# A change to a kernel

A Trainium2 kernel in raw Bass. Each change is traced through the code before it is run; then its result is given, and at the end why.

## The inputs

The reference program's inputs, by name, type and shape:

~~~text
x: float32 [64, 256, 256]
adj: float32 [256, 256]
L0_gnn_W1: float32 [256, 512]
L0_gnn_W2: float32 [512, 1024]
L0_gnn_W3: float32 [1024, 256]
L1_gnn_W1: float32 [256, 128]
L1_gnn_b1: float32 [128]
L1_gnn_W2: float32 [128, 256]
L1_gnn_b2: float32 [256]
~~~

## The kernel

This version passes the check below. Parts that the changes do not touch are left out, as marked.

~~~python
from contextlib import ExitStack
import concourse.bass as bass
from concourse import mybir
F32 = mybir.dt.float32
ALU = mybir.AluOpType
ACT = mybir.ActivationFunctionType
AX = mybir.AxisListType
P = 128
N = 256
NB = N // P
LAST = N - 2
C0 = 16
# ... lines 13 to 15 left out
ROUNDS_OF = 16
# ... lines 17 to 26 left out
def gnn_spectral_kernel(nc, x, adj, g_w1, g_w2, g_w3, s_w1, s_b1, s_w2, s_b2, out):
    B = x.shape[0]
    F = x.shape[2]
# ... lines 30 to 32 left out
    FB, H1B, H2B = F // P, H1 // P, H2 // P
# ... lines 34 to 37 left out
    with ExitStack() as ctx:
# ... lines 39 to 54 left out
        w2 = sb("w2", [P, H1B, H2])
# ... lines 56 to 101 left out
        step = sb("step", [P, 1])
# ... lines 103 to 132 left out
        U = sb("U", [P, NB, N])
        UT = sb("UT", [P, NB, N])
        xl = sb("xl", [P, 2, NB, F])
        xres = sb("xr", [P, 2, NB, F])
        xin = sb("xin", [P, SLOTS2, NB, F])
# ... lines 138 to 140 left out
        aggT = sb("aggT", [P, 2, FB, N])
        hid = sb("hid", [P, 2, NB, H1])
        agg2T = sb("agg2T", [P, 2, H1B, N])
        hid2T = sb("hid2T", [P, 2, H2B, N])
        g3 = sb("g3", [P, 2, NB, F])
        res = sb("res", [P, 2, NB, F])
# ... lines 147 to 158 left out
        ring = ps[4:8]
        p2 = [ps[0:4], ps[4:8]]
        load_adj, load_w = sem("load_adj"), sem("load_w")
# ... lines 162 to 175 left out
        ln_sum, ln_mean, ln_sq, ln_p, h_ready = sem("ln_sum"), sem("ln_mean"), sem("ln_sq"), sem("ln_p"), sem("h_ready")
# ... lines 177 to 179 left out
        unit, evac, x1_ready, x1_saved = sem("unit"), sem("evac"), sem("x1_ready"), sem("x1_saved")
# ... lines 181 to 184 left out
        sums_ready, turn_s, added, fin = sem("sums_ready"), sem("turn_s"), sem("added"), sem("fin")
        s_out, fin_ready, shifted, stored = sem("s_out"), sem("fin_ready"), sem("shifted"), sem("stored")
        LN_AT = (1, 5)
        FROM_ONE = (v_saved, house_v, sturm_v, vec_v, evac, x1_ready, fin_ready)
        primer = sb("primer", [P, len(FROM_ONE)])
        block = ctx.enter_context(nc.Block())
        def blocks(k0):
# ... lines 192 to 224 stand in the diff
            return hid2T[:, j, 4 * half + d:4 * half + d + 2, :]
        def moving_sum(n):
            return hid2_block(*{1: ("C22", 1), 2: ("C22", 0), 3: ("C21", 0), 4: ("C21", 1)}[n])
        def kept(p, half):
            if p in ("P2", "P7", "P3", "P4"):
                return hid2_block({"P2": "C11", "P7": "C22", "P3": "C12", "P4": "C21"}[p], half)
            whole = lambda t: t[:, :, :, :].rearrange("p a b n -> p a (b n)")
            return {"P1": (h2T[:, 0, :, :], h2T[:, 1, :, :]), "P6": (whole(proj), whole(spec)),
                    "P5": (backT[:, :, :], h2[:, 3, :, :])}[p][half]
        S_TURNS = [(n, half) for half in range(2) for n in (1, 2, 3, 4)]
        ADDS = [(name, half) for name in ("U2", "C11", "U4", "U3", "C22", "C12", "C21") for half in range(2)]
        LAST_OF = {"U2": "P6", "C11": "P2", "U4": "P5", "U3": "P7", "C22": "P7", "C12": "P3", "C21": "P4"}
# ... lines 237 to 257 stand in the diff
                for place in range(2):
                    for i, m in slot[place]:
# ... lines 260 to 281 stand in the diff
                    fins[name, half] = free + 0.2
                    summed[-1] = min(summed[-1], limit[name])
            where = turned + summed
            where = [min(where[n:]) for n in range(len(where))]
# ... lines 286 to 292 stand in the diff
                latest = max(latest, fins[name, half])
                events[min(int((latest + 0.4) // tau), limit[name])].append((latest, "fin", n))
# ... lines 295 to 300 stand in the diff
            for dst, src in ((w1, g_w1), (w2, g_w2), (w3, g_w3), (v1, s_w1)):
                sp.dma_start(dst[:, :, :], src.rearrange("(b p) n -> p b n", p=P)).then_inc(load_w, 16)
            sp.dma_start(v2[:, :], s_w2).then_inc(load_w, 16)
            sp.dma_start(c1[:, :], s_b1.rearrange("(p o) -> p o", o=1)).then_inc(load_w, 16)
            sp.dma_start(c2[:, :], s_b2.rearrange("(o n) -> o n", o=1).to_broadcast([P, F])).then_inc(load_w, 16)
            def load(dst, sems, pair):
                for j in range(2):
                    sp.dma_start(dst[:, j, :, :], xrows[bass.ds(2 * pair + j, 1), :, :, :]
                                 .rearrange("o p b f -> p (o b) f")).then_inc(sems[j], 16)
            def save_pair(pair):
                sp.wait_ge(x1_ready, 2 * pair + 3)
# ... lines 312 to 314 left out
                sp.wait_ge(x1_saved, 32 * pair + 32)
            load(xl, load_xl, 0)
            load(xres, load_xr, 0)
            sp.wait_ge(h_ready, 2)
            load(xl, load_xl, 1)
            with sp.Fori(0, PAIRS - 2) as t:
                sp.wait_ge(h_ready, 2 * t + 4)
# ... lines 322 to 324 left out
            def load_one(b, slot):
                sp.dma_start(xin[:, slot, :, :], x1rows[bass.ds(b, 1), :, :, :]
                             .rearrange("o p b f -> p (o b) f")).then_inc(load_x1[slot], 16)
            def store_one(b, slot):
                sp.wait_ge(fin_ready, b + 2)
                sp.dma_start(outrows[bass.ds(b, 1), :, :, :].rearrange("o p b f -> p (o b) f"),
                             xin[:, slot, :, :]).then_inc(stored, 16)
                sp.wait_ge(stored, 16 * b + 16)
            for b in range(SLOTS2 // 2):
# ... lines 334 to 340 stand in the diff
            with sp.Fori(0, B // SLOTS2 - 1) as t:
# ... lines 342 to 347 left out
        def _(pool):
# ... lines 349 to 353 left out
            pool.memset(V[:, :, :], 0.0).then_inc(consts, 1)
# ... lines 355 to 361 stand in the diff
            pool.affine_select(out=below[:, :, :], in_=below[:, :, :], compare_op=ALU.is_gt, fill=0.0, base=0,
# ... lines 363 to 374 left out
            def ln_minus_mean(pair, j):
                st = stat[:, j, :, :]
                n = 2 * pair + j
                pool.wait_ge(ln_sum, n + 1)
                pool.tensor_tensor(st[:, 1, :], st[:, 0, :], coef[:, 0, :], ALU.mult).then_inc(ln_mean, 1)
            def ln_scale(pair, j):
                st = stat[:, j, :, :]
                n = 2 * pair + j
                pool.wait_ge(ln_sq, n + 1)
                pool.tensor_tensor(st[:, 3, :], st[:, 2, :], coef[:, 1, :], ALU.mult).then_inc(ln_p, 1)
                pool.wait_ge(ln_p, 4 * n + 1)
                pool.tensor_tensor(st[:, 3, :], st[:, 3, :], coef[:, 2, :], ALU.add).then_inc(ln_p, 1)
                pool.wait_ge(ln_p, 4 * n + 2)
# ... lines 388 to 396 stand in the diff
                a, b, op = {1: (lower[0], lower[1], ALU.add), 2: (weight_sum(half, 1), upper[0], ALU.subtract),
                            3: (upper[0], lower[0], ALU.subtract), 4: (upper[1], weight_sum(half, 2), ALU.subtract)}[n]
                if n > 1:
                    pool.wait_ge(sums_ready, 4 * half + n - 1)
                pool.tensor_tensor(weight_sum(half, n), a, b, op).then_inc(sums_ready, 1)
# ... lines 402 to 410 stand in the diff
                p1, u2, p5 = kept("P1", half), kept("P6", half), kept("P5", half)
                c11, c12, c21, c22 = (hid2_block(c, half) for c in ("C11", "C12", "C21", "C22"))
# ... lines 413 to 434 stand in the diff
                            ln_scale(t + 1, LN_AT.index(s - 2))
                        for kind, n in pool_turns[s]:
                            if kind == "T":
# ... lines 438 to 445 stand in the diff
            pool.wait_ge(halved, 1)
# ... lines 447 to 462 left out
            def strassen_sums(pair, more):
                for n in range(1, 5):
                    sum_of_moving(pair, n)
                for n in range(len(ADDS)):
                    if more and n % 4 == 0 and n < 8:
                        ln_minus_mean(pair + 1, n // 4)
                    if more and n % 4 == 2 and n < 8:
                        ln_scale(pair + 1, n // 4)
# ... lines 471 to 478 stand in the diff
                pool.wait_ge(ln2_v, 4 * NB * pair + 4 * NB)
# ... lines 480 to 485 left out
                pool.tensor_tensor(rs[:, s, 3, :], rs[:, s, 2, :], coef[:, 3, :], ALU.mult).then_inc(ln2_p, 1)
# ... lines 487 to 494 stand in the diff
        @block.scalar
        def _(act):
            act.wait_ge(deg_ready, 1)
            act.activation(small[:, 3, :], small[:, 2, :], ACT.Sqrt).then_inc(deg_root, 1)
            def step_root(k, c0):
                act.wait_ge(house_v, HOUSE * k + 2)
                act.activation(squares[:, c0:N], xr[:, c0:N], ACT.Square, accum_out=root_s[:, 0:1]).then_inc(sq, 1)
                act.wait_ge(sq, k + 1)
                act.activation(root_s[:, 1:2], root_s[:, 0:1], ACT.Sqrt, bias=tiny[:, 0:1]).then_inc(root, 1)
# ... lines 504 to 514 left out
            def ln_apply(pair, j):
                act.wait_ge(ln_p, 4 * (2 * pair + j) + 4)
                for b in range(NB):
                    ins = act.activation(h[:, j, b, :], xl[:, j, b, :], ACT.Relu,
                                         bias=stat[:, j, 5, b:b + 1], scale=stat[:, j, 4, b:b + 1])
                ins.then_inc(h_ready, 1)
            LN = (ln_sums, ln_squares, ln_apply)
            def evacuate(pair, i):
# ... lines 523 to 561 stand in the diff
            act.activation(gramV[:, :, :].rearrange("p a n -> p (a n)"), ps[3][:, 0:2 * P], ACT.Copy)
            act.activation(VT[:, :, :].rearrange("p a n -> p (a n)"), ps[2][:, 0:3 * P],
                           ACT.Copy).then_inc(gram_saved, 1)
            def save_join(n):
                act.wait_ge(t_made, n + 1)
                if n < 2 * TREE and n % 2 == 0:
                    ins = act.activation(Gn[:, :, :].rearrange("p a n -> p (a n)"), ps[0][:, 0:2 * P],
                                         ACT.Copy, scale=-1.0)
                elif n < 2 * TREE:
                    ins = act.activation(Tt[:, :, :, :].rearrange("p o a n -> p (o a n)"), ps[1][:, :], ACT.Copy)
                elif n == 2 * TREE:
                    ins = act.activation(Rn[:, :], ps[0][:, 0:N], ACT.Copy, scale=-1.0)
# ... lines 574 to 577 left out
                elif n == 2 * TREE + 3:
                    ins = act.activation(Xn[:, :], ps[0][:, N:2 * N], ACT.Copy, scale=-1.0)
                else:
                    ins = act.activation(QT[:, 1, :], ps[1][:, 0:N], ACT.Copy)
                ins.then_inc(t_saved, 1)
            def normalise(pair, slot):
                for j in range(2):
                    act.wait_ge(ln2_p, 4 * (2 * pair + j) + 4)
                    for r in range(NB):
                        ins = act.activation(h2[:, (slot + j) % 4, r, :], xin[:, slot + j, r, :], ACT.Relu,
                                             bias=rs[:, j, 3, r:r + 1], scale=rs[:, j, 1, r:r + 1])
                    ins.then_inc(h2_ready, 1)
# ... lines 590 to 606 stand in the diff
            pair_body(FIRST_ROUND, True, True)
            with act.Fori(FIRST_ROUND + 1, PAIRS - 2) as t:
# ... lines 609 to 611 left out
            pair_body(PAIRS - 2, True)
            pair_body(PAIRS - 1, False)
            def save_turned(pair):
                for j in range(2):
                    act.wait_ge(turned, 2 * pair + j + 1)
                    act.activation(h2T[:, j, :, :].rearrange("p a n -> p (a n)"), p2[j][0][:, :],
                                   ACT.Copy).then_inc(turned_saved, 1)
            def save_back(pair):
                for j in range(2):
                    act.wait_ge(back, 2 * pair + j + 1)
                    act.activation(backT[:, j, :], p2[j][2][:, 0:N], ACT.Copy).then_inc(back_saved, 1)
# ... lines 623 to 636 left out
        def _(dve):
# ... lines 638 to 675 left out
            def householder(k, c0, bl):
                b0, here, rest = bl[0], k + 1, slice(k + 1, N)
                def done(i):
                    dve.wait_ge(house_v, HOUSE * k + i + 1)
                def at(ins, n=1):
# ... lines 681 to 694 left out
                for b in bl:
                    ins = dve.scalar_tensor_tensor(prods[:, b, rest], A[:, b, rest], 1.0, xr[:, rest],
# ... lines 697 to 773 left out
            def sturm_counts(pts, W):
                size = ROUNDS_OF * 2 * W
# ... lines 776 to 778 left out
                def at(ins):
# ... lines 780 to 782 left out
                def minus_points(g):
                    i, n = ROUNDS_OF * g, ROUNDS_OF if g < TWO_WAY else 1
                    for d, diag in ((0, Db[:, i:i + n]), (1, Db[:, N - n - i:N - i][:, ::-1])):
                        ins = dve.tensor_tensor(piv[g % 2][:, 0:n, d, :],
# ... lines 787 to 946 left out
            for level in range(LEVELS, -1, -1):
                nodes = 2 ** level
                size = N // nodes
# ... lines 950 to 979 left out
            def statistics(j, slot, turn):
                dve.wait_ge(load_x1[slot], 16 * turn + 16)
                for r in range(NB):
                    dve.bn_stats(bn[:, j, r, :], xin[:, slot, r, :]).then_inc(ln2_v, 1)
# ... lines 984 to 1000 left out
            dve.tensor_copy(flat(U), ps[1][:, :]).then_inc(u_saved, 1)
            dve.tensor_copy(flat(UT), ps[2][:, :]).then_inc(u_saved, 1)
# ... lines 1003 to 1018 left out
            def add_shift(j, slot):
                dve.tensor_tensor(xin[:, slot, :, :], xin[:, slot, :, :], shift[:, :, :], ALU.add).then_inc(shifted, 1)
            def add_x1(pair, j, slot):
                dve.wait_ge(s_out, 2 * pair + j + 1)
                dve.wait_ge(shifted, 2 * pair + j + 1)
                dve.tensor_tensor(xin[:, slot, :, :], p2[j][3][:, :].rearrange("p (a n) -> p a n", a=NB),
                                  xin[:, slot, :, :], ALU.add).then_inc(fin_ready, 1)
            def body(pair, q, more, turn):
# ... lines 1027 to 1030 left out
                if more:
                    after = (q + 2) % (SLOTS2 // 2)
# ... lines 1033 to 1052 left out
        def _(pe):
# ... lines 1054 to 1060 left out
            def row(dst, col, bl):
                for b in bl:
                    ins = pe.transpose(dst[:, P * b:P * b + P], col(b).to_broadcast([P, P]), ident[:, 0, 0:P])
                return ins
            pe.wait_ge(dis_ready, 1)
# ... lines 1066 to 1073 stand in the diff
                    return sum([group(half[f], [(h[:, j, b, P * f:P * f + P], weightT[:, b, :]) for b in range(NB)])
                                for f in range(FB)], [])
                if stage == "hid":
                    return group(bank[:, :], [(aggT[:, j, f, P * q:P * q + P], w1[:, f, :]) for f in range(FB)])
# ... lines 1078 to 1085 stand in the diff
                    b11, b12, b21, b22 = (agg2T[:, c, 2 * k:2 * k + 2, :] for k in range(2) for c in range(2))
                    left, right = {"P1": (w2_block(j, 0, 0), b11), "P2": (w2_block(j, 0, 1), b21),
                                   "P3": (weight_sum(j, 4), b22), "P4": (w2_block(j, 1, 1), moving_sum(4)),
                                   "P5": (weight_sum(j, 1), moving_sum(1)), "P6": (weight_sum(j, 2), moving_sum(2)),
                                   "P7": (weight_sum(j, 3), moving_sum(3))}[stage]
                    return sum([group(half[c], [(left[:, d, P * c:P * c + P], right[:, d, :]) for d in range(2)])
# ... lines 1092 to 1124 stand in the diff
            def step_q(k, bl):
                pe.wait_ge(q_ready, k + 1)
                row(p_q, lambda b: qcol[:, b:b + 1], bl).then_inc(qrow, 1)
            pe.wait_ge(load_w, 16 * 7)
# ... lines 1129 to 1144 stand in the diff
            pe.wait_ge(diag_ready, 1)
# ... lines 1146 to 1154 left out
            for n, (b, a) in enumerate(((0, 0), (1, 0), (1, 1))):
# ... lines 1156 to 1162 stand in the diff
                ins = pe.transpose(ps[c // 4][:, P * (c % 4):P * (c % 4) + P], cnt0[:, c:c + 1].to_broadcast([P, P]),
# ... lines 1164 to 1195 left out
            def second_rows(_):
                pe.wait_ge(t_saved, 2 * TREE + 2)
                pe.matmul(ps[0][:, 0:N], V[:, 1, P:2 * P], QT[:, 1, :], start=True, stop=True).then_inc(t_made, 1)
            def second_solved(_):
                pe.wait_ge(t_saved, 2 * TREE + 3)
                pe.matmul(ps[0][:, N:2 * N], Tt[:, 0, 1, :], M2[:, :], start=True, stop=True).then_inc(t_made, 1)
            def second_applied(_):
                pe.wait_ge(t_saved, 2 * TREE + 4)
                pe.matmul(ps[1][:, 0:N], eye, QT[:, 1, :], start=True, stop=False)
# ... lines 1205 to 1217 stand in the diff
                    for b in range(NB):
# ... lines 1219 to 1242 left out
            def eigenvectors(_):
# ... lines 1244 to 1247 left out
                pe.transpose(ps[3][:, 0:P], c1[:, 0:1].to_broadcast([P, P]), ident[:, 0, 0:P]).then_inc(bias_rows, 1)
# ... lines 1249 to 1262 stand in the diff
                return ins
# ... lines 1264 to 1270 stand in the diff
                            ins = pe.transpose(p2[j][0][:, N * f + P * r:N * f + P * r + P],
                                               h2[:, 2 * s + j, r, P * f:P * f + P], ident[:, 0, 0:P])
                    ins.then_inc(turned, 1)
            def second(pair, s, more):
                for j in range(2):
                    pe.wait_ge(turned_saved, 2 * pair + j + 1)
                    run(sum([group(p2[j][1][:, HS * r:HS * r + HS],
                                   [(h2T[:, j, f, P * r:P * r + P], v1[:, f, :]) for f in range(FB)])
                             for r in range(NB)], [])).then_inc(projected, 1)
                for j in range(2):
                    pe.wait_ge(proj_saved, 2 * pair + j + 1)
                    run(sum([group(p2[j][1][:, HS * (NB + m):HS * (NB + m) + HS],
# ... lines 1283 to 1286 left out
                for j in range(2):
                    pe.wait_ge(spec_saved, 2 * pair + j + 1)
                    run(group(p2[j][2][:, 0:N],
                              [(spec[:, j, m, :], UT[:, m, :]) for m in range(NB)])).then_inc(back, 1)
# ... lines 1291 to 1304 left out
def kernel(**inputs):
# ... lines 1306 to 1311 left out
    for name in _INS:
        a = _np.ascontiguousarray(inputs[name])
        arrays[f"in_{name}_dram"] = a
        args.append(nc.dram_tensor(f"in_{name}_dram", a.shape, _mybir.dt.from_np(a.dtype), kind="ExternalInput").ap())
    for i, (shape, dtype) in enumerate(_OUTS):
        dt = _mybir.dt.from_np(_np.dtype(dtype))
        args.append(nc.dram_tensor(f"out_{i}_dram", shape, dt, kind="ExternalOutput").ap())
# ... lines 1319 to 1321 left out
~~~

## The check

Each version is built for the chip and then run in the instruction-level simulator with its race detector on. The run must end, and the outputs must be finite and agree with the reference within bounds. A version can fail by a data race, a semaphore race, a deadlock, NaN or inf, wrong values, a read of memory that it has not written, or a refusal by the build. The simulator fills memory that was never written with NaN and refuses most reads of bytes that still belong to an earlier tile. The race detector takes semaphore waits and drains, with what follows from them, as order. Queue order serves between TensorE's matmuls and transposes, except in the row-tile case below; on another engine it does not order a compute instruction's write after an earlier compute instruction's read, whatever the distance. It also counts as data races, when nothing orders them, two engines on one PSUM bank and 32-partition quadrant, reads included; two matmuls from different row tiles of one tiling mode into one bank and quadrant; and two Pool instructions in which different Q7 cores both read or both write the same 16 partitions, the cores being counted from each operand's start partition. A wait on an engine's compute instruction covers its earlier compute instructions. Most reads of SBUF or PSUM bytes last written under another tensor's name are refused, padding included.

## Change 1, to the kernel above

~~~diff
--- before.py
+++ after.py
@@ -192,33 +192,54 @@
             return range(1 if k0 + 1 >= P else 0, NB)
         def columns(k0):
             return max(k0, P) if k0 + 1 >= P else k0
-        GROUPS = [(0, 1, 11, 0.54), (1, 4, 11, 0.54), (4, 6, 12, 0.54), (6, 8, 12, 0.54), (8, 10, 12, 0.54),
-                  (10, 11, 12, 0.54), (11, 14, 12, 0.54), (14, 17, 12, 0.54), (17, 19, 13, 0.54), (19, 21, 14, 0.54)]
+        GROUPS = [(0, 2, 11, 0.54), (2, 4, 11, 0.54), (4, 6, 12, 0.54), (6, 8, 12, 0.54), (8, 10, 12, 0.54),
+                  (10, 11, 12, 0.54), (11, 14, 14, 0.54), (14, 17, 14, 0.54), (17, 20, 14, 0.54)]
         WITH_STEPS = GROUPS[-1][1]
         FIRST_STEP = [sum((b - a) * n for a, b, n, _ in GROUPS[:g]) for g in range(len(GROUPS))]
         TAIL = range(FIRST_STEP[-1] + (GROUPS[-1][1] - GROUPS[-1][0]) * GROUPS[-1][2], LAST)
         PAIRS = B // 2
         REFINE_AT, REFINE_EVERY, TURN_AT, VECTORS_AT = 14, 4, 54, 58
         FIRST_ROUND = WITH_STEPS + 2
-        PRODUCTS = [(p, half) for p in ("P1", "P6", "P2", "P5", "P7", "P3", "P4") for half in range(2)]
-        UNITS = [("agg", j, 0) for j in range(2)] + [("hid", j, q) for j in range(2) for q in range(NB)]
-        UNITS += [("agg2", j, q) for q in range(H1B // 2) for j in range(2)]
-        UNITS += [(p, half, 0) for p, half in PRODUCTS]
-        UNITS += [(st, j, 0) for st in ("g3", "res") for j in (1, 0)]
+        UNITS = [(s, j, q) for s, parts in
+                 (("agg", 1), ("hid", NB), ("agg2", H1B // 2), ("hid2", H2B // 2), ("g3", 1), ("res", 1))
+                 for j in range(2) for q in range(parts)]
         NU = len(UNITS)
         AT = {n: i for i, n in enumerate(UNITS)}
-        PRIMED = 4
-        FIRST_P = AT["P1", 0, 0]
-        SIZE = {"g3": 16}
-        PARTS = {"g3": 4}
-        FRAGS = [(i, p, PARTS.get(st, 1)) for i, (st, _, _) in enumerate(UNITS) for p in range(PARTS.get(st, 1))]
-        WORK = [(i, m, 2 if st == "hid" else 1) for i, (st, _, _) in enumerate(UNITS)
-                for m in range(2 if st == "hid" else SIZE.get(st, 4))]
+        SIZE = {"agg": 4, "hid": 4, "agg2": 4, "hid2": 8, "g3": 16, "res": 4}
+        PARTS = {"agg": 1, "hid": 1, "agg2": 1, "hid2": 2, "g3": 4, "res": 1}
+        WORK = [(i, m, SIZE[st] // (2 if st == "hid" else SIZE[st])) for i, (st, _, _) in enumerate(UNITS)
+                for m in range(2 if st == "hid" else SIZE[st])]
+        SEVEN_FROM = 11
+        PRODUCTS = [(p, half) for p in ("P1", "P6", "P2", "P5", "P7", "P3", "P4") for half in range(2)]
+        UNITS7 = [("agg", j, 0) for j in range(2)] + [("hid", j, q) for j in range(2) for q in range(NB)]
+        UNITS7 += [("agg2", j, q) for q in range(H1B // 2) for j in range(2)]
+        UNITS7 += [(p, half, 0) for p, half in PRODUCTS]
+        UNITS7 += [(st, j, 0) for st in ("g3", "res") for j in (1, 0)]
+        NU7 = len(UNITS7)
+        AT7 = {n: i for i, n in enumerate(UNITS7)}
+        FIRST_P = AT7["P1", 0, 0]
+        SIZE7 = {"g3": 16}
+        FRAGS7 = [(i, p, 4 if st == "g3" else 1) for i, (st, _, _) in enumerate(UNITS7)
+                  for p in range(4 if st == "g3" else 1)]
+        WORK7 = [(i, m, 2 if st == "hid" else 1) for i, (st, _, _) in enumerate(UNITS7)
+                 for m in range(2 if st == "hid" else SIZE7.get(st, 4))]
+        def seven(first):
+            return first >= SEVEN_FROM
+        def done7(pair):
+            return NU7 * pair - (NU7 - NU) * SEVEN_FROM
+        def beside(steps, share, work):
+            filled = [([], []) for _ in range(steps)]
+            total, done = sum(size for _, _, size in work), 0
+            for i, m, size in work:
+                step, place = divmod(done * steps / total, 1)
+                filled[int(step)][int(place >= share)].append((i, m))
+                done += size
+            return filled
         def w2_block(half, out, k):
             c = (2 * half + out) * N
             return w2[:, 2 * k:2 * k + 2, c:c + N]
         def weight_sum(half, n):
-            return {1: xin[:, 4 + half, :, :], 2: xin[:, 6 + half, :, :], 3: w2_block(half, 1, 0),
+            return {1: xin[:, 4 + half, :, :], 2: xin[:, 6 + half, :, :], 3: (U, UT)[half][:, :, :],
                     4: (adj_sb, adjT)[half][:, :, :]}[n]
         def hid2_block(name, half):
             j, d = {"C11": (0, 0), "C21": (0, 2), "C22": (1, 2), "C12": (1, 0)}[name]
@@ -237,21 +258,12 @@
         FINS = [(name, half) for name in ("C11", "C22", "C12", "C21") for half in range(2)]
         ADD_AT = {a: n for n, a in enumerate(ADDS)}
         FIN_AT = {a: n for n, a in enumerate(FINS)}
-        def beside(steps, share):
-            filled = [([], []) for _ in range(steps)]
-            total, done = sum(size for _, _, size in WORK), 0
-            for i, m, size in WORK:
-                step, place = divmod(done * steps / total, 1)
-                filled[int(step)][int(place >= share)].append((i, m))
-                done += size
-            return filled
-        REFLECTORS_AT = 10
         def placed(steps, share):
-            filled = beside(steps, share)
+            filled = beside(steps, share, WORK7)
             tau = 65.0 / steps
-            total, done = sum(size for _, _, size in WORK), 0
+            total, done = sum(size for _, _, size in WORK7), 0
             ready, first, last = {}, {}, {}
-            for i, m, size in WORK:
+            for i, m, size in WORK7:
                 done += size
                 ready[i] = done * steps * tau / total + 0.5
             for s, slot in enumerate(filled):
@@ -260,22 +272,22 @@
                         first.setdefault((i, m), s)
                         last[i] = s
             free, evicted = 0.0, {}
-            for i in range(NU):
+            for i in range(NU7):
                 free = evicted[i] = max(ready[i], last[i] * tau + 2.5, free) + 0.65
             free, turned, summed = 0.0, [], []
             pool_turns = [[] for _ in range(steps)]
-            needed = {2: first[AT["P6", 0, 0], 0], 3: first[AT["P7", 0, 0], 0], 4: first[AT["P4", 0, 0], 0],
-                      1: first[AT["P5", 0, 0], 0]}
+            needed = {2: first[AT7["P6", 0, 0], 0], 3: first[AT7["P7", 0, 0], 0], 4: first[AT7["P4", 0, 0], 0],
+                      1: first[AT7["P5", 0, 0], 0]}
             for n in range(1, 5):
-                start = max(free, evicted[AT["agg2", 1, 0 if n == 1 else 1]])
+                start = max(free, evicted[AT7["agg2", 1, 0 if n == 1 else 1]])
                 free = start + 1.45
                 turned.append(min(int(max(start - 3.2, 0) // tau), needed[n]))
-            g3_first, g3_second = AT["g3", 1, 0], AT["g3", 0, 0]
+            g3_first, g3_second = AT7["g3", 1, 0], AT7["g3", 0, 0]
             limit = {"C11": first[g3_second, 0], "C22": first[g3_first, 0], "C12": first[g3_first, 4],
                      "C21": first[g3_second, 4]}
             fins = {}
             for name, half in ADDS:
-                start = max(free, evicted[AT[LAST_OF[name], half, 0]])
+                start = max(free, evicted[AT7[LAST_OF[name], half, 0]])
                 free = start + 1.45
                 summed.append(int(max(start - 3.2, 0) // tau))
                 if name in limit:
@@ -286,7 +298,7 @@
             for n, s in enumerate(where):
                 pool_turns[s].append(("T", n + 1) if n < 4 else ("add", n - 4))
             events = [[] for _ in range(steps)]
-            for i in range(NU):
+            for i in range(NU7):
                 events[last[i]].append((ready[i], "evac", i))
             latest = 0.0
             for n, (name, half) in enumerate(FINS):
@@ -295,6 +307,9 @@
             early = [[e[1:] for e in sorted(es) if e[0] <= s * tau + 2.2] for s, es in enumerate(events)]
             late = [[e[1:] for e in sorted(es) if e[0] > s * tau + 2.2] for s, es in enumerate(events)]
             return early, late, pool_turns
+        REFLECTORS_AT = 10
+        def completed(slot):
+            return [i for i, m in slot if m == (2 if UNITS[i][0] == "hid" else SIZE[UNITS[i][0]]) - 1]
         @block.sync
         def _(sp):
             sp.dma_start(adj_sb[:, :, :], adj.rearrange("(b p) n -> p b n", p=P)).then_inc(load_adj, 16)
@@ -334,7 +349,7 @@
                 load_one(b, b)
             save_pair(PAIRS - 2)
             load(xres, load_xr, PAIRS - 1)
-            sp.wait_ge(unit, NU * (PAIRS - 1) + AT["g3", 1, 0])
+            sp.wait_ge(unit, done7(PAIRS - 1) + AT7["g3", 1, 0])
             for b in range(SLOTS2 // 2, SLOTS2):
                 load_one(b, b)
             save_pair(PAIRS - 1)
@@ -355,7 +370,7 @@
             for i, value in enumerate((-1.0 / F, 1.0 / F, LN_EPS, -1.0)):
                 pool.memset(coef[:, i, :], value).then_inc(consts, 1)
             for i, first in enumerate(FROM_ONE):
-                pool.memset(primer[:, i:i + 1], 0.0).then_inc(first, PRIMED if first is evac else 1)
+                pool.memset(primer[:, i:i + 1], 0.0).then_inc(first, 2 if first is evac else 1)
             pool.wait_ge(consts, 10)
             pool.affine_select(out=ident[:, :, :], in_=ident[:, :, :], compare_op=ALU.not_equal, fill=1.0, base=0,
                                pattern=[[P, NB], [-1, N]], channel_multiplier=1).then_inc(consts, 1)
@@ -388,9 +403,9 @@
                 pool.tensor_tensor(st[:, 4, :], st[:, 3, :], mhalf[:, :], ALU.pow).then_inc(ln_p, 1)
                 pool.wait_ge(ln_p, 4 * n + 3)
                 pool.tensor_tensor(st[:, 5, :], st[:, 1, :], st[:, 4, :], ALU.mult).then_inc(ln_p, 1)
-            def add_x(pair, j):
+            def add_x(pair, j, seven_=False):
                 pool.wait_ge(load_xr[j], 16 * pair + 16)
-                pool.wait_ge(evac, NU * pair + AT["res", j, 0] + 1 + PRIMED)
+                pool.wait_ge(evac, (done7(pair) + AT7["res", j, 0] if seven_ else NU * pair + AT["res", j, 0]) + 3)
                 pool.tensor_tensor(xres[:, j, :, :], xres[:, j, :, :], res[:, j, :, :], ALU.add).then_inc(x1_ready, 1)
             def sum_of_weights(n, half):
                 upper, lower = [w2_block(half, 0, k) for k in range(2)], [w2_block(half, 1, k) for k in range(2)]
@@ -402,9 +417,9 @@
             def sum_of_moving(pair, n):
                 a, b = {1: (agg2T[:, 1, 0:2, :], agg2T[:, 0, 0:2, :]), 2: (agg2T[:, 1, 2:4, :], moving_sum(1)),
                         3: (agg2T[:, 1, 2:4, :], agg2T[:, 1, 0:2, :]), 4: (agg2T[:, 0, 2:4, :], moving_sum(2))}[n]
-                pool.wait_ge(evac, NU * pair + AT["agg2", 1, 0 if n == 1 else 1] + 1 + PRIMED)
+                pool.wait_ge(evac, done7(pair) + AT7["agg2", 1, 0 if n == 1 else 1] + 3)
                 if n in (2, 4):
-                    pool.wait_ge(turn_s, 4 * pair + n - 1)
+                    pool.wait_ge(turn_s, 4 * pair - 4 * SEVEN_FROM + n - 1)
                 pool.tensor_tensor(moving_sum(n), a, b, ALU.subtract).then_inc(turn_s, 1)
             def add_products(pair, n):
                 name, half = ADDS[n]
@@ -413,22 +428,22 @@
                 dst, a, b = {"U2": (u2, p1, u2), "C11": (c11, p1, c11), "U4": (p1, u2, p5), "U3": (u2, u2, c22),
                              "C22": (c22, u2, p5), "C12": (c12, p1, c12), "C21": (c21, u2, c21)}[name]
                 after = {"U2": None, "C11": None, "U4": "C11", "U3": "U4", "C22": "U3", "C12": "U4", "C21": "U3"}[name]
-                pool.wait_ge(evac, NU * pair + AT[LAST_OF[name], half, 0] + 1 + PRIMED)
+                pool.wait_ge(evac, done7(pair) + AT7[LAST_OF[name], half, 0] + 3)
                 if after:
-                    pool.wait_ge(added, len(ADDS) * pair + ADD_AT[after, half] + 1)
+                    pool.wait_ge(added, len(ADDS) * pair - len(ADDS) * SEVEN_FROM + ADD_AT[after, half] + 1)
                 pool.tensor_tensor(dst, a, b, ALU.add).then_inc(added, 1)
             for j in range(2):
                 ln_minus_mean(0, j)
                 ln_scale(0, j)
-            pool.wait_ge(load_w, 16 * 7)
             for (first, last, steps, share), k0 in zip(GROUPS, FIRST_STEP):
-                _, _, pool_turns = placed(steps, share)
+                pool_turns = placed(steps, share)[2] if seven(first) else [[]] * steps
                 with pool.Fori(first, last) as t:
                     for s in range(steps):
                         keep_reflector(steps * t + (k0 - steps * first) + s, blocks(k0)[0])
-                        if first == 0:
-                            for n, half in S_TURNS[2 * s:2 * s + 2]:
-                                sum_of_weights(n, half)
+                        if last == SEVEN_FROM and s < len(S_TURNS):
+                            if s == 0:
+                                pool.wait_ge(load_w, 16 * 7)
+                            sum_of_weights(*S_TURNS[s])
                         if s in LN_AT:
                             ln_minus_mean(t + 1, LN_AT.index(s))
                         if s - 2 in LN_AT:
@@ -438,8 +453,8 @@
                                 sum_of_moving(t, n)
                             else:
                                 add_products(t, n)
-                    for j in range(2):
-                        add_x(t, j)
+                    for j in (1, 0) if seven(first) else (0, 1):
+                        add_x(t, j, seven(first))
             for k in TAIL:
                 keep_reflector(k, NB - 1)
             pool.memset(halves[:, :, :], 0.0).then_inc(halved, 1)
@@ -471,8 +486,8 @@
                     add_products(pair, n)
             with pool.Fori(WITH_STEPS, PAIRS - 1) as t:
                 strassen_sums(t, True)
-                for j in range(2):
-                    add_x(t, j)
+                for j in (1, 0):
+                    add_x(t, j, True)
             strassen_sums(PAIRS - 1, False)
             def ln2_scalars(pair, s):
                 b = 2 * pair + s
@@ -487,8 +502,8 @@
             for pair in range(2):
                 for s in range(2):
                     ln2_scalars(pair, s)
-            for j in range(2):
-                add_x(PAIRS - 1, j)
+            for j in (1, 0):
+                add_x(PAIRS - 1, j, True)
             with pool.Fori(2, PAIRS) as t:
                 for s in range(2):
                     ln2_scalars(t, s)
@@ -523,39 +538,65 @@
                 stage, j, q = UNITS[i]
                 dst = {"agg": lambda: aggT[:, j, :, :], "hid": lambda: hid[:, j, q:q + 1, :],
                        "agg2": lambda: agg2T[:, j, 2 * q:2 * q + 2, :],
-                       "g3": lambda: g3[:, j, :, :], "res": lambda: res[:, j, :, :]}.get(stage, lambda: kept(stage, j))()
+                       "hid2": lambda: hid2T[:, j, 2 * q:2 * q + 2, :],
+                       "g3": lambda: g3[:, j, :, :], "res": lambda: res[:, j, :, :]}[stage]()
                 act.wait_ge(unit, NU * pair + i + 1)
                 if stage == "res":
                     act.wait_ge(x1_ready, 2 * pair + 1)
+                act.activation(dst.rearrange("p a n -> p (a n)"), ring[i % 4][:, :],
+                               ACT.Relu if stage in ("hid", "hid2") else ACT.Copy).then_inc(evac, 1)
+            def evacuate7(pair, i):
+                stage, j, q = UNITS7[i]
+                dst = {"agg": lambda: aggT[:, j, :, :], "hid": lambda: hid[:, j, q:q + 1, :],
+                       "agg2": lambda: agg2T[:, j, 2 * q:2 * q + 2, :],
+                       "g3": lambda: g3[:, j, :, :], "res": lambda: res[:, j, :, :]}.get(stage, lambda: kept(stage, j))()
+                act.wait_ge(unit, done7(pair) + i + 1)
+                if stage == "res":
+                    act.wait_ge(x1_ready, 2 * pair + 1)
                 if (stage, j) == ("P7", 0):
-                    act.wait_ge(turn_s, 4 * pair + 4)
+                    act.wait_ge(turn_s, 4 * pair - 4 * SEVEN_FROM + 4)
                 act.activation(dst.rearrange("p a n -> p (a n)"), ring[i % 4][:, :],
                                ACT.Relu if stage == "hid" else ACT.Copy).then_inc(evac, 1)
             def finish(pair, n):
-                act.wait_ge(added, len(ADDS) * pair + ADD_AT[FINS[n]] + 1)
+                act.wait_ge(added, len(ADDS) * pair - len(ADDS) * SEVEN_FROM + ADD_AT[FINS[n]] + 1)
                 block_ = hid2_block(*FINS[n]).rearrange("p a n -> p (a n)")
                 act.activation(block_, block_, ACT.Relu).then_inc(fin, 1)
             def event(pair, kind, n):
                 if kind == "evac":
-                    evacuate(pair, n)
+                    evacuate7(pair, n)
                 else:
                     finish(pair, n)
             for j in range(2):
                 for part in LN:
                     part(0, j)
             for (first, last, steps, share), k0 in zip(GROUPS, FIRST_STEP):
-                early_events, late_events, _ = placed(steps, share)
+                if seven(first):
+                    early_events, late_events, _ = placed(steps, share)
+                    with act.Fori(first, last) as t:
+                        for s in range(steps):
+                            step_root(steps * t + (k0 - steps * first) + s, columns(k0))
+                            for kind, n in early_events[s]:
+                                event(t, kind, n)
+                            for j, at in enumerate(LN_AT):
+                                if 0 <= s - at < 6 and (s - at) % 2 == 0:
+                                    LN[(s - at) // 2](t + 1, j)
+                            for kind, n in late_events[s]:
+                                event(t, kind, n)
+                    continue
+                work_beside = beside(steps, share, WORK)
                 with act.Fori(first, last) as t:
                     for s in range(steps):
                         k = steps * t + (k0 - steps * first) + s
                         step_root(k, columns(k0))
-                        for kind, n in early_events[s]:
-                            event(t, kind, n)
+                        for i in completed(work_beside[s - 1][1]) if s else []:
+                            evacuate(t, i)
                         for j, at in enumerate(LN_AT):
                             if 0 <= s - at < 6 and (s - at) % 2 == 0:
                                 LN[(s - at) // 2](t + 1, j)
-                        for kind, n in late_events[s]:
-                            event(t, kind, n)
+                        for i in completed(work_beside[s][0]):
+                            evacuate(t, i)
+                    for i in completed(work_beside[-1][1]):
+                        evacuate(t, i)
             for k in TAIL:
                 step_root(k, columns(k))
             act.wait_ge(gram_v, 1)
@@ -590,17 +631,17 @@
             LN_AFTER = {0: [(0, 0)], 3: [(1, 0)], 4: [(0, 1)], 5: [(2, 0)], 7: [(1, 1)], 9: [(2, 1)]}
             FINS_AFTER = {9: [0, 1], 11: [2], 12: [3], 13: [4, 5, 6, 7]}
             def pair_body(pair, more, joins=False):
-                for f, (i, part, parts) in enumerate(FRAGS):
+                for f, (i, part, parts) in enumerate(FRAGS7):
                     if joins and 0 <= f - REFLECTORS_AT < JOINS:
                         save_join(f - REFLECTORS_AT)
                     if part < parts - 1:
                         continue
-                    evacuate(pair, i)
+                    evacuate7(pair, i)
                     for part_of_ln, j in LN_AFTER.get(i - FIRST_P, []) if more else []:
                         LN[part_of_ln](pair + 1, j)
                     for n in FINS_AFTER.get(i - FIRST_P, []):
                         finish(pair, n)
-                    if not more and i == AT["P4", 1, 0]:
+                    if not more and i == AT7["P4", 1, 0]:
                         normalise(0, 0)
             with act.Fori(WITH_STEPS, FIRST_ROUND) as t:
                 pair_body(t, True)
@@ -1066,8 +1107,8 @@
             row(p_q, lambda b: small[:, 7, b:b + 1], range(NB)).then_inc(dis_rows, 1)
             def group(dst, terms):
                 return [(dst, a, b, n == 0, n == len(terms) - 1) for n, (a, b) in enumerate(terms)]
-            def unit_matmuls(i):
-                stage, j, q = UNITS[i]
+            def unit_matmuls(i, seven_=False):
+                stage, j, q = UNITS7[i] if seven_ else UNITS[i]
                 bank = ring[i % 4]
                 half = [bank[:, 0:N], bank[:, N:2 * N]]
                 if stage == "agg":
@@ -1078,8 +1119,11 @@
                 if stage == "agg2":
                     return sum([group(half[c], [(hid[:, j, b, P * (2 * q + c):P * (2 * q + c) + P], weightT[:, b, :])
                                                 for b in range(NB)]) for c in range(2)], [])
+                if stage == "hid2":
+                    return sum([group(half[c], [(w2[:, d, P * (2 * q + c):P * (2 * q + c) + P], agg2T[:, j, d, :])
+                                                for d in range(H1B)]) for c in range(2)], [])
                 if stage == "g3":
-                    order = ((0, 1, 4, 5, 2, 3, 6, 7), (2, 3, 6, 7, 0, 1, 4, 5))[j]
+                    order = ((0, 1, 4, 5, 2, 3, 6, 7), (2, 3, 6, 7, 0, 1, 4, 5))[j] if seven_ else range(H2B)
                     return sum([group(half[m], [(hid2T[:, j, d, P * m:P * m + P], w3[:, d, :]) for d in order])
                                 for m in range(NB)], [])
                 if stage[0] == "P":
@@ -1092,33 +1136,52 @@
                                 for c in range(2)], [])
                 return sum([group(half[m], [(weightT[:, b, P * m:P * m + P], g3[:, j, b, :]) for b in range(NB)])
                             for m in range(NB)], [])
-            BEFORE = {"hid": "agg", "agg2": "hid", "res": "g3"}
+            BEFORE = {"hid": "agg", "agg2": "hid", "hid2": "agg2", "g3": "hid2", "res": "g3"}
             def unit_waits(pair, i):
                 stage, j, _ = UNITS[i]
                 if stage == "agg":
                     pe.wait_ge(h_ready, 2 * pair + j + 1)
-                need = [n for n, (st, jj, _) in enumerate(UNITS) if st == BEFORE.get(stage) and jj == j]
-                pe.wait_ge(evac, NU * pair + max(need + [i - 4]) + 1 + PRIMED)
-                if stage in ("P5", "P6", "P7", "P4"):
-                    pe.wait_ge(turn_s, 4 * pair + {"P5": 1, "P6": 2, "P7": 3, "P4": 4}[stage])
-                if (stage, j) == ("P6", 0):
-                    pe.wait_ge(sums_ready, len(S_TURNS))
-                if stage == "g3":
-                    pe.wait_ge(fin, len(FINS) * pair + FIN_AT["C22" if j else "C11", 1] + 1)
+                    pe.wait_ge(evac, NU * pair + j + 1)
+                else:
+                    need = max(n for n, (st, jj, _) in enumerate(UNITS) if st == BEFORE[stage] and jj == j)
+                    pe.wait_ge(evac, NU * pair + max(need, i - 4) + 3)
             def work(pair, i, first, last):
                 if first == 0:
                     unit_waits(pair, i)
-                if first == 4 and UNITS[i][0] == "g3":
-                    pe.wait_ge(fin, len(FINS) * pair + FIN_AT["C12" if UNITS[i][1] else "C21", 1] + 1)
                 mms = unit_matmuls(i)
                 for dst, a, b, start, stop in mms[first:last]:
                     ins = pe.matmul(dst, a, b, start=start, stop=stop)
                 if last == len(mms):
                     ins.then_inc(unit, 1)
+            def unit_waits7(pair, i):
+                stage, j, _ = UNITS7[i]
+                n = 4 * pair - 4 * SEVEN_FROM
+                if stage == "agg":
+                    pe.wait_ge(h_ready, 2 * pair + j + 1)
+                    pe.wait_ge(evac, done7(pair) + j + 1)
+                    return
+                need = [n_ for n_, (st, jj, _) in enumerate(UNITS7) if st == BEFORE.get(stage) and jj == j]
+                pe.wait_ge(evac, done7(pair) + max((need if stage in ("hid", "agg2", "res") else []) + [i - 4]) + 3)
+                if stage in ("P5", "P6", "P7", "P4"):
+                    pe.wait_ge(turn_s, n + {"P5": 1, "P6": 2, "P7": 3, "P4": 4}[stage])
+                if (stage, j) == ("P6", 0):
+                    pe.wait_ge(sums_ready, len(S_TURNS))
+            def work7(pair, i, first, last):
+                stage, j, _ = UNITS7[i]
+                if first == 0:
+                    unit_waits7(pair, i)
+                if stage == "g3" and first in (0, 4):
+                    block_ = (("C11", "C21"), ("C22", "C12"))[j][first // 4]
+                    pe.wait_ge(fin, len(FINS) * pair - len(FINS) * SEVEN_FROM + FIN_AT[block_, 1] + 1)
+                mms = unit_matmuls(i, True)
+                for dst, a, b, start, stop in mms[first:last]:
+                    ins = pe.matmul(dst, a, b, start=start, stop=stop)
+                if last == len(mms):
+                    ins.then_inc(unit, 1)
             def fragment(pair, f):
-                i, part, parts = FRAGS[f]
-                n = len(unit_matmuls(i)) // parts
-                work(pair, i, n * part, n * part + n)
+                i, part, parts = FRAGS7[f]
+                n = len(unit_matmuls(i, True)) // parts
+                work7(pair, i, n * part, n * part + n)
             def step_x(k, bl):
                 pe.wait_ge(col_ready, k + 1)
                 row(p_x, lambda b: xc[:, b:b + 1], bl).then_inc(xrow, 1)
@@ -1129,16 +1192,17 @@
             pe.wait_ge(w_ready, 1)
             for (first, last, steps, share), k0 in zip(GROUPS, FIRST_STEP):
                 bl = blocks(k0)
-                work_beside = beside(steps, share)
+                work_beside = beside(steps, share, WORK7 if seven(first) else WORK)
+                part_of = work7 if seven(first) else work
                 with pe.Fori(first, last) as t:
                     for s in range(steps):
                         k = steps * t + (k0 - steps * first) + s
                         step_x(k, bl)
                         for i, m in work_beside[s][0]:
-                            work(t, i, m, m + 1)
+                            part_of(t, i, m, m + 1)
                         step_q(k, bl)
                         for i, m in work_beside[s][1]:
-                            work(t, i, m, m + 1)
+                            part_of(t, i, m, m + 1)
             for k in TAIL:
                 step_x(k, range(NB - 1, NB))
                 step_q(k, range(NB - 1, NB))
@@ -1156,7 +1220,7 @@
                 ins = pe.transpose(ps[2][:, P * n:P * n + P], V[:, b, P * a:P * a + P], ident[:, 0, 0:P])
             ins.then_inc(gram_v, 1)
             with pe.Fori(WITH_STEPS, FIRST_ROUND) as t:
-                for f in range(len(FRAGS)):
+                for f in range(len(FRAGS7)):
                     fragment(t, f)
             pe.wait_ge(cnt_ready, 1)
             for c in range(C0):
@@ -1205,13 +1269,13 @@
                 pe.matmul(ps[1][:, 0:N], VT[:, 2, :], Xn[:, :], start=False, stop=True).then_inc(t_made, 1)
             joins = [(part, l) for l in range(TREE) for part in (cross, join)]
             joins += [(part, 0) for part in (first_rows, first_applied, second_rows, second_solved, second_applied)]
-            for f in range(len(FRAGS)):
+            for f in range(len(FRAGS7)):
                 if 0 <= f - REFLECTORS_AT < JOINS:
                     part, arg = joins[f - REFLECTORS_AT]
                     part(arg)
                 fragment(FIRST_ROUND, f)
             with pe.Fori(FIRST_ROUND + 1, PAIRS - 2) as t:
-                for f in range(len(FRAGS)):
+                for f in range(len(FRAGS7)):
                     fragment(t, f)
             def product(bank, lhs, rhs):
                 for m in range(NB):
@@ -1249,14 +1313,14 @@
             pe.wait_ge(t_saved, JOINS)
             eigenvalue_row()
             between = [(turn_z, 0)] + [(part, n) for n in range(REFINE) for part in (gram_and_tz, ztz, correction)]
-            BETWEEN = dict(zip(range(REFINE_AT, 2 * len(FRAGS), REFINE_EVERY), between))
+            BETWEEN = dict(zip(range(REFINE_AT, 2 * len(FRAGS7), REFINE_EVERY), between))
             BETWEEN[TURN_AT] = (turn_z, 1)
             BETWEEN[VECTORS_AT] = (eigenvectors, 0)
-            for n in range(2 * len(FRAGS)):
+            for n in range(2 * len(FRAGS7)):
                 if n in BETWEEN:
                     part, arg = BETWEEN[n]
                     part(arg)
-                fragment(PAIRS - 2 + n // len(FRAGS), n % len(FRAGS))
+                fragment(PAIRS - 2 + n // len(FRAGS7), n % len(FRAGS7))
             def run(mms):
                 for dst, a, b, start, stop in mms:
                     ins = pe.matmul(dst, a, b, start=start, stop=stop)
@@ -1264,7 +1328,7 @@
             def turn_features(pair, s, start=False):
                 for j in range(2):
                     if start and j:
-                        pe.wait_ge(evac, NU * PAIRS + PRIMED)
+                        pe.wait_ge(evac, done7(PAIRS) + 2)
                     pe.wait_ge(h2_ready, 2 * pair + j + 1)
                     for f in range(FB):
                         for r in range(NB):
~~~

### Trace

1. The diff in order.
- GROUPS is regrouped. UNITS and WORK become a plain list with "hid2"; the old list becomes UNITS7, WORK7 and FRAGS7, used from pair SEVEN_FROM = 11. `done7` is new, and `weight_sum(half, 3)` moves from w2 to `(U, UT)[half]`.
- `placed` reads the *7 names, and `completed` is new.
- SP: the `unit` wait uses `done7`.
- Pool: the evac primer goes from 4 to 2; `add_x`, `sum_of_moving` and `add_products` get new offsets; the weight sums move to the group ending at 11; the order of j becomes (1, 0) from pair 11 on.
- ACT: `evacuate` and `evacuate7`; early groups use `beside` and `completed`.
- PE: a "hid2" branch, `unit_waits7`, `work7`, and FRAGS7 in the later rounds.

2. Step totals. 2·11 + 2·11 + 3·(2·12) + 12 + 3·(3·14) = 22 + 22 + 72 + 12 + 126 = 254 = LAST, so TAIL is empty. The old sum is 11 + 33 + 72 + 12 + 36 + 36 + 26 + 28 = 254. Step 128 still opens the group at pair 11, so `blocks` switches exactly where it did.

3. Sizes of the new list, with H1B = 4, H2B = 8, FB = 2 (bank-wide hid and the block indices imply these). The units are agg 0-1, hid 2-5, agg2 6-9, hid2 10-17, g3 18-19, res 20-21, so NU = 22. Matmul counts: hid2 gives 2 columns × 4 = 8, g3 2 × 8 = 16, both as in SIZE. Total weight is 8+16+16+64+32+8 = 144. NU7 = 2+4+4+14+4 = 28. `done7(11)` = 308 − 66 = 242 = 22·11, so the `unit` and `evac` counts join exactly.

4. Does the ring survive NU = 22, which is 2 mod 4? Unit 0 uses ring[0], last used by unit 20 of the previous pair; its wait `evac >= NU*pair + j + 1` minus the primer of 2 means 22·pair − 1 evacuations, which includes unit 20. Unit 1 waits one more, including 21. Units 2 and up wait `max(need, i-4) + 3`, which is unit i−4 evacuated plus the primer. At pair 11, unit 0 needs 243, i.e. 241 real evacuations, and ring[0] was read by the 241st. In pair 12 unit 0 asks `done7(12)+1` = 271, 269 real, past unit 24. The first pair's waits of 1 and 2 are both met by the single Pool increment of 2, before ACT can post any. Bank reuse closes.

5. Data waits of the plain list: hid2 j0 (10) needs max(7, 6), hid2 j1 (14) max(9, 10), g3 j0 (18) max(13, 14), g3 j1 (19) 17, res 20 and 21 need 18 and 19. All name the producing unit or a later one. Each hid2 half is one complete accumulation group before the next starts in its bank. By the Trainium skill's PSUM page a `first_mm` clears the bank's bits and not its data, so the finished half stays.

6. Can PE and ACT block each other in the early groups? ACT evacuates slot s[1] only after `step_root(k+1)`, which needs PE's `step_x(k+1)`, queued behind slot s[1]. A unit that starts in the same [1] slot as its need completes would hang.
- With 12 steps, step = done//12 and [1] takes remainders 7-11. Unit 2 starts at 8, need ends at 3 in [0]. Unit 4 starts at 16 in step 1[0], need ends at 7. Unit 8 at 32 (step 2[1]) needs unit 5, last entry 22 (step 1). Unit 10 at 40 (step 3[0]) needs 7, ending at 31 in step 2[1], evacuated early in step 3. Unit 18 at 104 needs 14, ending at 79. Unit 20 at 136 needs 18, ending at 119. Unit 21 at 140 (step 11[1]) needs 19, ending at 135 in step 11[0].
- With 11 steps of 13.09, [1] from 7.07: unit 2 at 8 needs 3 in [0]; unit 6 at 24 (step 1[1]) needs unit 3, last entry 14 in step 1[0]; unit 9 at 36 needs 22 in step 1; unit 19 at 120 (step 9[0]) needs 103 in step 7; unit 21 at 140 needs 135 in step 10[0], while [1] starts at 138.
No pair shares a [1] slot. The leftovers of the last step are evacuated after the loop body, before the next `step_root`. The seven groups all use 14 steps and share 0.54, for which `placed` computes the same lists as before.

7. Weight sums. Group (10, 11) has one trip of 12 steps; s = 0..7 run S_TURNS, preceded at s = 0 by `pool.wait_ge(load_w, 16 * 7)`. Eight increments of `sums_ready`; the internal wait 4·half + n − 1 matches the order. Sources are w2 blocks, which nothing overwrites now, so hid2 of pairs 0-10 reads clean weights. PE waits for 8 at ("P6", 0), before P5, P7 and P3; P1 reads only w2.

8. Do U and UT hold the third sum until its last read? [P, 2, 256] fits [P, NB, N]. Pool writes them before PE's P7 reads. Printed writers are the two `dve.tensor_copy` lines from ps[1] and ps[2]. The eigenvector part runs at VECTORS_AT = 58; FRAGS7 has 34 entries, so it stands before fragment 24 of the last pair, after P4. P7 of that pair is units 18-19, earlier on PE. A wait on the eigenvector matmuls covers them. The copies' wait and any hidden use of U as scratch are left out; nothing printed conflicts.

9. hid2T at the change of pairs. Pool's first `moving_sum(1)` in pair 11 overwrites hid2T read by g3 of pair 10. It waits `evac >= done7(11) + 7 + 3`, i.e. unit 7 of pair 11 evacuated; ACT waited for that unit, and PE issued g3 earlier. The same chain covers ACT's hid2 writes.

10. Offsets of the other counters. At pair 11 Pool's `turn_s` waits reduce to n − 1, PE's to 1, 2, 3 and 4 for P5, P6, P7 and P4, ACT's to 4, `added` to ADD_AT + 1, `fin` to FIN_AT + 1, all starting from zero. The g3 table gives C11/C21 for j = 0 and C22/C12 for j = 1, the old pairs, at first = 0 and 4.

11. P units wait i−4 only: P1 half 0 is unit 10, waits for unit 6 = agg2 j0 q0 = b11. P2 (14) waits for 10, past unit 8 = b21. P3 waits past unit 9. These close.

12. `add_x`: plain 22·pair + 20 + j + 3, seven `done7` + AT7 + 3, the right evacuations. ACT's res evacuation waits for `x1_ready` 2·pair + 1, both adds of the pair before. SP's new wait is `done7(PAIRS-1)` + 24 units, after every P, so xin slots 4-7 are free.

13. No fault was found. The riskiest access is the third weight sum in U and UT; it closes by PE's `sums_ready` wait and by VECTORS_AT lying after the last P7. What remains is hidden use of U, UT or a removed name in unseen lines. The forecast is a pass.

Verdict before the run: it passes the check (chance of passing: 85 in 100).

### Result

The version passed the check. It also gave the right result on a Trainium2 chip.

## Why change 1 passed

A near version failed with a data race:

~~~text
RaceCondition: Single-core race (core 0)
READ(w2) without proper synchronization with prior op WRITE(w2) which is Pool instruction #399, but this READ is only synchronized with Pool instructions through #398.
Prior Instruction I-1399 :  PL TensorTensor wait:S[sums_ready]>=2 out=[dt.float32@w2_set+256:[[4096, 128], [1024, 2], [1, 256]]] in=[dt.float32@w2_set:[[4096, 128], [1024, 2], [1, 256]], dt.float32@w2_set+256:[[4096, 128], [1024, 2], [1, 256]]] op=AluOpType.subtract  update:S[sums_ready]++1
[cut]
~~~

From that version to this one:

~~~diff
--- before.py
+++ after.py
@@ -240,5 +240,5 @@
             return w2[:, 2 * k:2 * k + 2, c:c + N]
         def weight_sum(half, n):
-            return {1: xin[:, 4 + half, :, :], 2: xin[:, 6 + half, :, :], 3: w2_block(half, 1, 0),
+            return {1: xin[:, 4 + half, :, :], 2: xin[:, 6 + half, :, :], 3: (U, UT)[half][:, :, :],
                     4: (adj_sb, adjT)[half][:, :, :]}[n]
         def hid2_block(name, half):
~~~

The new plain `hid2` units could most easily have broken on w2. They read `w2[:, d, P * (2 * q + c):P * (2 * q + c) + P]`, the raw weights, in pairs 0 to 10. Pool makes its eight weight sums in the one-trip group of pair 10, at s = 0 to 7.

The near version wrote sum 3 into `w2_block(half, 1, 0)`. Its message prints that write: out `w2_set+256`, `[1024, 2], [1, 256]`, wait `sums_ready>=2`, so half 0, n = 3, at s = 2. The reader is not named. It is likely PE's `hid2` with q = 1, whose columns 256 to 511 are those; for j = 0 it starts in step 4. Printed P5, P6, P7 and P3 reads follow `pe.wait_ge(sums_ready, len(S_TURNS))`, and P1, P2 and P4 read other blocks. `unit_waits` has no `sums_ready` wait. The rule comes from the message: a read needs synchronization with the earlier write.

Here sum 3 goes to `(U, UT)[half]`, so no printed line overwrites w2 after its load. PE reads U and UT in P7 behind the `sums_ready` wait, and `VECTORS_AT` = 58 puts the eigenvectors after the last P7.

The kernel before the change also wrote sum 3 into w2; it had no `hid2` unit, and only P7 read that block on PE.

The trace in hindsight. The forecast was right, and for the real cause: step 7 decided it with "which nothing overwrites now, so hid2 of pairs 0-10 reads clean weights", and step 8 asked whether U and UT last until P7.

Step 7 is false in "Sources are w2 blocks": sum 2 also reads `weight_sum(half, 1)` and sum 4 reads `weight_sum(half, 2)`, both in xin. The wait `4 * half + n - 1` covers both.

Step 11's "P units wait i−4 only" holds for `evac` alone: in `unit_waits7` P5, P6, P7 and P4 also wait on `turn_s`, and ("P6", 0) waits on `sums_ready`.

Step 8 leaned on left-out lines for the wait before `dve.tensor_copy(flat(U), ps[1][:, :])` and for hidden use of U as scratch. The simulator pass shows no race there in that run, and the chip gave the right result.

To carry over. When a change brings back a reader of whole weights beside code that builds sums in place of a weight block, check every read of that block against the pair in which the sum is written, and the waits on each reader's path.
